# A change to a kernel

A Trainium2 kernel in raw Bass. Each change is traced through the code before it is run; then its result is given, and at the end why.

## The inputs

From the reference program:

~~~python
kernel_name = 'mk_hybrid_d2_jaxref_r8_0ae144'
~~~

The reference program's inputs, by name, type and shape:

~~~text
L0_attn_a_hidden_states: float32 [8, 256, 256]
L0_attn_a_Wq: float32 [2048, 256]
L0_attn_a_Wk: float32 [2048, 256]
L0_attn_a_Wv: float32 [2048, 256]
L0_attn_a_Wg: float32 [2048, 256]
L0_attn_a_Wo: float32 [256, 2048]
L0_attn_a_Ws1: float32 [16, 256]
L0_attn_a_Ws2: float32 [1024, 16]
L0_attn_a_bs2: float32 [1024]
L0_attn_a_g_norm_weight: float32 [128]
L0_attn_b_norm_w: float32 [256]
L0_attn_b_in_proj_w: float32 [3072, 256]
L0_attn_b_in_proj_b: float32 [3072]
L0_attn_b_conv_w: float32 [1536, 1, 4]
L0_attn_b_conv_b: float32 [1536]
L0_attn_b_x_proj_w: float32 [3096, 1536]
L0_attn_b_x_proj_b: float32 [3096]
L0_attn_b_A_log: float32 [24]
L0_attn_b_log2_alpha_base: float32 [24]
L0_attn_b_log2_beta: float32 [24]
L0_attn_b_surprise_ema: float32 [24]
L0_attn_b_out_proj_w: float32 [256, 1536]
L0_attn_b_out_proj_b: float32 [256]
L0_attn_b_res_gate: float32 [1]
L0_ffn_w_gate_up: float32 [2048, 256]
L0_ffn_w_proj: float32 [256, 1024]
L1_attn_a_qkv: float32 [256, 768]
L1_attn_a_o_proj: float32 [256, 256]
L1_attn_a_gamma: float32 [256]
L1_attn_a_beta: float32 [256]
L1_attn_b_w_q: float32 [256, 2048]
L1_attn_b_w_kv: float32 [256, 1024]
L1_attn_b_w_dense: float32 [2048, 256]
L1_ffn_gate_w: float32 [64, 256]
L1_ffn_w1: float32 [64, 176, 256]
L1_ffn_w2: float32 [64, 256, 176]
L1_ffn_w3: float32 [64, 176, 256]
L1_ffn_sw1: float32 [352, 256]
L1_ffn_sw2: float32 [256, 352]
L1_ffn_sw3: float32 [352, 256]
~~~

## The kernel

This version passes the check below. Parts that the changes do not touch are left out, as marked.

~~~python
from contextlib import ExitStack
import concourse.bass as bass
from concourse import mybir
F32 = mybir.dt.float32
BF16 = mybir.dt.bfloat16
F32R = mybir.dt.float32r
U32 = mybir.dt.uint32
I32 = mybir.dt.int32
ALU = mybir.AluOpType
ACT = mybir.ActivationFunctionType
AX = mybir.AxisListType
P = 128
BATCH, SEQ, D = 8, 256, 256
TILES = BATCH * SEQ // P
KD = D // P
TPB = SEQ // P
EPS_LN = 1e-5
EPS_F32 = 1.1920929e-07
def ds(i, n):
    return bass.ds(i, n)
class Steps:
    def __init__(self, engine, sem):
        self.engine, self.sem, self.base, self.n, self.first = engine, sem, 0, 0, 0
# ... lines 24 to 27 left out
    def wait(self, n):
        self.engine.wait_ge(self.sem, self.base + n)
# ... lines 30 to 43 left out
def pipelined(engine, rounds, step, per_round=None, steps=None):
# ... lines 45 to 58 left out
class Scope:
    def __init__(self, nc, layer):
        self.nc, self.layer, self.stack, self.sems = nc, layer, ExitStack(), []
# ... lines 62 to 68 left out
    def sb(self, name, shape, dt=F32):
        return self.stack.enter_context(self.nc.sbuf_tensor(f"{self.layer}_{name}", shape, dt))
    def ps(self, name, shape, dt=F32):
        return self.stack.enter_context(self.nc.psum_tensor(f"{self.layer}_{name}", shape, dt))
    def sem(self, name):
        self.sems.append(self.nc.alloc_semaphore(name=f"{self.layer}_{name}"))
        return self.sems[-1]
class SharedParts:
    def __init__(self, sync, gate_up, project, tanh, hidden, keep, store, all_stored, turns, gate, rounds, tiles, chunks):
# ... lines 78 to 85 stand in the diff
    def __init__(self, s):
        self.x = s.sb("x", [P, TILES, D])
        self.xT = s.sb("xT", [P, KD, TILES * P])
        self.ident = s.sb("ident", [P, P])
        self.upper = s.sb("upper", [P, P])
        self.ones = s.sb("ones", [P, P])
        self.minus_half = s.sb("minus_half", [P, TILES])
        self.ssm_norm_w, self.gamma, self.beta = (s.sb(n, [P, KD]) for n in ("ssm_norm_w", "gamma", "beta"))
def setup_block(nc, g, a, x_in, load=None):
    with Scope(nc, "setup") as s:
        loaded, made, own = s.sem("x_loaded"), s.sem("constants_made"), s.sem("pool_steps")
        with nc.Block() as block:
            @block.sync
            def _(sp):
                for h in range(4):
                    t = slice(h * TILES // 4, (h + 1) * TILES // 4)
# ... lines 102 to 119 left out
NT = TILES // 2
def norm_block(nc, g, layer, second=None, scale=None, bias=None, residual=False, keep=None, load=None, make=None, then=None, early=None):
    halves = range(2)
    ring, behind = 4, 3
    POOL_TILES = 6
    with Scope(nc, f"{layer}_norm") as s:
        stats = s.sb("stats", [P, TILES, 6])
        work = s.sb("work", [P, 9, TILES])
        xr = None if keep is not None else [s.sb(f"xr{i}", [P, D]) for i in range(ring)]
        ps = [s.ps(f"ps{i}", [P, KD, P]) for i in range(ring)] if then is None else then.turns
        stats_ready, dve_steps = s.sem("stats_ready"), s.sem("dve_steps")
        var_ready, rstd_ready, pool_steps = s.sem("var_ready"), s.sem("rstd_ready"), s.sem("pool_steps")
        xr_ready, turned, stored, kept_ready, added, added_late = (
            s.sem(n) for n in ("xr_ready", "turned", "stored", "kept_ready", "added", "added_late"))
        mean, ve, rstd, ratio, rstd2, both, shift = (work[:, i, :] for i in range(7))
        tmp, tmp2 = work[:, 7, :], work[:, 8, :]
        def normed(t):
            return keep[:, t, :] if keep is not None else xr[t % ring][:]
        with nc.Block() as block:
            @block.sync
# ... lines 140 to 146 stand in the diff
                st = Steps(dve, dve_steps)
                V = nc.vector
                def collect(h):
                    for t in range(h * NT, (h + 1) * NT):
                        V.bn_stats(stats[:, t, :], g.x[:, t, :]).then_inc(stats_ready, 1)
                def variance(h):
                    c = slice(h * NT, (h + 1) * NT)
                    dve.wait_ge(stats_ready, (h + 1) * NT)
                    st.mark(V.tensor_tensor(tmp[:, c], stats[:, c, 1], stats[:, c, 4], ALU.subtract))
# ... lines 156 to 165 left out
                def apply(h):
                    r = both if second is not None else rstd
                    dve.wait_ge(rstd_ready, h + 1)
                    for t in range(h * NT, (h + 1) * NT):
                        if keep is None:
                            wait(dve, turned, t - ring + 1)
                        V.tensor_scalar(normed(t), g.x[:, t, :], mean[:, t:t + 1], r[:, t:t + 1],
                                        ALU.subtract, ALU.mult).then_inc(xr_ready, 1)
# ... lines 174 to 179 left out
                if residual:
                    dve.wait_ge(kept_ready, 2)
                    for t in range(POOL_TILES, TILES):
                        dve.wait_ge(xr_ready, t + 1)
                        V.tensor_scalar(g.x[:, t, :], g.x[:, t, :], ratio[:, t:t + 1], shift[:, t:t + 1],
                                        ALU.mult, ALU.subtract).then_inc(added_late, 1)
                    dve.wait_ge(added_late, TILES - POOL_TILES)
# ... lines 187 to 189 left out
            def _(pool):
# ... lines 191 to 194 left out
                half = g.minus_half[:, 0:NT]
                def scales(h):
                    c = slice(h * NT, (h + 1) * NT)
                    pool.wait_ge(var_ready, h + 1)
                    if second is None:
                        G.tensor_tensor(rstd[:, c], ve[:, c], half, ALU.pow).then_inc(rstd_ready, 1)
# ... lines 201 to 209 left out
                if residual:
# ... lines 211 to 213 left out
                    for t in range(POOL_TILES):
                        pool.wait_ge(xr_ready, t + 1)
                        G.tensor_scalar(g.x[:, t, :], g.x[:, t, :], ratio[:, t:t + 1], shift[:, t:t + 1],
                                        ALU.mult, ALU.subtract).then_inc(added, 1)
                    pool.wait_ge(added, POOL_TILES)
                if then:
                    then.gpsimd(pool)
            @block.tensor
# ... lines 222 to 235 stand in the diff
                    then.tensor(pe)
            @block.scalar
            def _(act):
                if early:
                    early.scalar(act)
                for t in range(TILES):
# ... lines 242 to 249 stand in the diff
                                             scale=scale[:, k:k + 1],
                                             bias=0.0 if bias is None else bias[:, k:k + 1]).then_inc(stored, 1)
                act.wait_ge(stored, TILES * KD)
                if then:
                    then.scalar(act)
def wait(engine, sem, value):
    if not (isinstance(value, int) and value <= 0):
        engine.wait_ge(sem, value)
def carry(nc, g, carrier, value):
    scratch, carried = carrier
    wait(nc.gpsimd, carried, value)
    one = g.ones[:, 0:1]
    nc.gpsimd.tensor_tensor(scratch[:], one, one, ALU.add).then_inc(carried, 1)
HA, DA, MA = 16, 128, 64
PAIRS = HA // 2
# ... lines 265 to 293 left out
def prep_attn_a(nc, g, s, w, w_first, wo, ws1, s1, gw, tri, stri, small, big):
    ps = [s.ps(f"ps{i}", [P, 512]) for i in range(2)]
    masked, s1_ready, s1_kept, done = (s.sem(n) for n in ("masked", "s1_ready", "s1_kept", "scaled"))
    with nc.Block() as block:
        @block.gpsimd
        def _(pool):
            nc.gpsimd.memset(s1[:], 1.0).then_inc(masked, 1)
            for i in range(2):
                for j in range(3):
                    nc.gpsimd.tensor_copy(tri[:, i, j, :], (g.ones if j == 1 else g.upper)[:]).then_inc(masked, 1)
# ... lines 304 to 315 left out
        def _(pe):
            pe.wait_ge(small, 96)
            for c in range(4):
                if c >= 2:
                    pe.wait_ge(s1_kept, c - 1)
                for k in range(KD):
                    last = nc.tensor.matmul(ps[c % 2][0:16, :], ws1[:, k, :], g.xT[:, k, c * 512:(c + 1) * 512],
                                            start=(k == 0), stop=(k == KD - 1))
                last.then_inc(s1_ready, 1)
        @block.scalar
        def _(act):
            act.wait_ge(masked, 7)
            for c in range(4):
                act.wait_ge(s1_ready, c + 1)
                nc.scalar.activation(s1[0:16, c * 512:(c + 1) * 512], ps[c % 2][0:16, :], ACT.Copy).then_inc(s1_kept, 1)
            act.wait_ge(s1_kept, 4)
def attn_a_block(nc, g, a, s, w, wo, ws2, s1, cos, sin, tri, stri):
    two = range(2)
    def ring(name, n, shape, dt=F32):
        return [s.sb(f"{name}{i}", shape, dt) for i in range(n)]
    xh, xl = (s.sb(f"x_{n}", [P, KD, TOKENS], F32R) for n in ("high", "low"))
# ... lines 337 to 340 left out
    th = ring("th", 2, [P, 2, DA])
# ... lines 342 to 352 left out
    minus_half = g.minus_half[:, 0:2 * TPB].rearrange("p (u t) -> p u t", u=2)
# ... lines 354 to 357 left out
    S = s.ps("S", [P, TPB, P])
    Y = s.ps("Y", [P, 512])
    T = Y[:, 0:SEQ]
    (x_high, x_low, w_high, w_low) = (s.sem(n) for n in ("x_high", "x_low", "w_high", "w_low"))
    w_staged = [s.sem(f"w_staged{i}") for i in two]
    slots_out, q_out, k_out, vg_out, sc_out, ok_out, sums_out, esT_out, qvT_out, w2_out, o_out, ogT_out, y_out = (
        s.sem(n) for n in ("slots_out", "q_out", "k_out", "vg_out", "sc_out", "ok_out", "sums_out", "esT_out", "qvT_out",
                           "w2_out", "o_out", "ogT_out", "y_out"))
    clipped, q_roped, k_roped, gs_kept, sc_masked, nmax_ready, enz_ready, qv_ready, w2_masked, og_ready, y_added = (
        s.sem(n) for n in ("clipped", "q_roped", "k_roped", "gs_kept", "sc_masked", "nmax_ready", "enz_ready", "qv_ready",
                           "w2_masked", "og_ready", "y_added"))
    es_ready, vg_kept, esT_kept, ex_ready, qvT_kept, oss_ready, ogT_high, ogT_low, wo_high, wo_low = (
        s.sem(n) for n in ("es_ready", "vg_kept", "esT_kept", "ex_ready", "qvT_kept", "oss_ready", "ogT_high", "ogT_low", "wo_high", "wo_low"))
    on_ready, eps_set, osse_ready, rstd_ready, dve_steps = (s.sem(n) for n in ("on_ready", "eps_set", "osse_ready", "rstd_ready", "dve_steps"))
    rounds = BATCH * PAIRS
# ... lines 373 to 377 left out
    with nc.Block() as block:
        @block.sync
        def _(sp):
            for c in range((PAIRS - 1) * CHUNKS):
                wait(sp, w_low, c - 1)
                at_ = PAIR_W + c * P
                sp.dma_start(stage[c % 2][:], a["w_qkvg"][:, at_:at_ + P].rearrange("(k p) n -> p k n", p=P)).then_inc(w_staged[c % 2], 16)
        @block.tensor
        def _(pe):
# ... lines 387 to 389 left out
            def step(n, front, mid, late, last_):
# ... lines 391 to 399 left out
                def project(out, at_, done):
                    for c in two:
                        for k in range(KD):
                            for i, j in PARTS:
                                last = mm(out[:, c, :], w[j][:, pr % 2, k, at_ + c * P:at_ + (c + 1) * P],
                                          x[i][:, k, t0:t0 + SEQ], start=(k + i + j == 0), stop=(k == KD - 1 and j == 1))
                    last.then_inc(done, 1)
# ... lines 407 to 724 left out
        def _(pool):
            G = nc.gpsimd
            def split_w(c):
                pr, at_ = c // CHUNKS + 1, (c % CHUNKS) * P
                high, low = (w[i][:, pr % 2, :, at_:at_ + P] for i in two)
# ... lines 730 to 747 left out
H_FF = 4 * D
GROUP = 64
def ternary_block(nc, g, layer, w_gate_up, w_proj, guT, wpT):
# ... lines 751 to 759 left out
    two = range(2)
    with Scope(nc, layer) as s:
# ... lines 762 to 768 left out
        ps = [s.ps(f"ps{i}", [P, W]) for i in two]
        loaded = [s.sem(f"loaded{i}") for i in range(3)]
        cast, abs_ready, sign_ready, hat_ready, quantised, out_ready, turned, stored, steps = (s.sem(n) for n in (
# ... lines 772 to 776 left out
        with nc.Block() as block:
            @block.sync
            def _(sp):
                for r, (source, u, _) in enumerate(whole):
                    wait(sp, cast, r - 2)
                    sp.dma_start(w32[r % 3][:].rearrange("p (u n) -> p u n", u=u), source).then_inc(loaded[r % 3], 16)
            @block.scalar
            def _(act):
                F = nc.scalar.activation
                def keep(r):
                    _, u, to = whole[r]
                    act.wait_ge(turned, r + 1)
                    F(to, ps[r % 2][:].rearrange("p (u k n) -> p u k n", u=u, n=P), ACT.Copy).then_inc(stored, 1)
                def start(r):
# ... lines 791 to 793 left out
                    F(wb[i][:], w32[r % 3][:], ACT.Copy).then_inc(cast, 1)
# ... lines 795 to 799 left out
                for r in range(groups):
# ... lines 801 to 804 left out
                    F(w_out[r % 2][:], wq[r % 2][:], ACT.Copy).then_inc(out_ready, 1)
# ... lines 806 to 808 left out
                act.wait_ge(stored, groups)
            @block.vector
            def _(dve):
                st = Steps(dve, steps)
                V = nc.vector
                for r in range(groups):
# ... lines 815 to 825 left out
                    st.done(V.tensor_tensor(diff[i][:], hat[i][:], wb[i][:], ALU.subtract))
                    wait(dve, out_ready, r - 1)
                    V.tensor_tensor(wq[i][:], wb[i][:], diff[i][:], ALU.add).then_inc(quantised, 1)
            @block.tensor
            def _(pe):
                for r in range(groups):
                    pe.wait_ge(out_ready, r + 1)
                    wait(pe, stored, r - 1)
# ... lines 834 to 840 stand in the diff
    rounds = TOKENS // NT
# ... lines 842 to 992 stand in the diff
LN2 = 0.6931471805599453
HB = BATCH // 2
HT, HTILES = HB * SEQ, HB * TPB
def bcast(ap, n):
    return ap.rearrange("(a n) -> a n", a=1).to_broadcast([P, n])
def ssm_layer(nc, g, a):
    norm_block(nc, g, "ssm", second=EPS_F32, scale=g.ssm_norm_w, residual=True)
    for half in range(2):
        with Scope(nc, f"ssm{half}") as s:
            xm = [s.sb(f"x_inner_{n}", [P, CM, HT], F32R) for n in ("high", "low")]
            tab = HeadTable(s)
            weights = ScanWeights(a, s)
            with Scope(nc, f"ssm{half}_conv") as f:
                conv_block(nc, g, a, f, xm, half, tab, weights)
            scan_block(nc, g, a, s, xm, tab, half, weights)
class HeadTable:
    def __init__(self, s):
        self.dm = s.sb("dm", [P, HTILES, 2 * HM])
        self.values = s.sb("head_values", [P, 4, HM])
        self.coef = s.sb("coef", [P, HM])
        self.ab = s.sb("alpha_base", [P, 2, HM])
BOUNDS = (0, 5, 10, CM)
KG = len(BOUNDS) - 1
class ScanWeights:
    def __init__(self, a, s):
# ... lines 1018 to 1045 left out
def conv_block(nc, g, a, s, xm, half, tab, weights):
    two = range(2)
    PAD = 3
    NT = 512
    RW, RA = 3, 3
# ... lines 1051 to 1055 left out
    acc = [s.sb(f"acc{i}", [P, HB, SEQ]) for i in range(RA)]
    th = [s.sb(f"th{i}", [P, HB, SEQ]) for i in two]
    xg = [s.sb(f"xg{i}", [P, HB, SEQ]) for i in two]
    ps = [[s.ps(f"ps{i}{t}", [P, NT]) for t in two] for i in two]
# ... lines 1060 to 1073 left out
    with nc.Block() as block:
# ... lines 1075 to 1097 left out
        def _(pe):
            def project(c):
                pe.wait_ge(w_loaded[c % RW], 16 * (c // RW + 1))
                for t in two:
                    wait(pe, ps_kept, 2 * (c - 2) + t + 1)
                    at = half * HT + t * NT
                    for k in range(KD):
                        last = nc.tensor.matmul(ps[c % 2][t][:], w[c % RW][:, k, :], g.xT[:, k, at:at + NT],
                                                start=(k == 0), stop=(k == KD - 1))
                    last.then_inc(ps_out, 1)
# ... lines 1108 to 1165 left out
        def _(pool):
            for i in two:
                nc.gpsimd.memset(xp[i][:, :, 0:PAD], 0.0).then_inc(padded, 1)
            nc.gpsimd.memset(bt[:], 0.0).then_inc(zeroed, 1)
# ... lines 1170 to 1223 left out
    two = range(2)
# ... lines 1225 to 1239 left out
    BC, xt, gz = par("BC", [P, 2, SEQ]), par("xt", [P, TPB, P]), par("gz", [P, TPB, P])
    sq = par("sq", [P, 2, SEQ])
    t1, t2 = (sq[1][:, h, 0:HTILES * HM].rearrange("p (t n) -> p t n", n=HM) for h in two)
    zt, zth = s.sb("zt", [P, TPB, P]), s.sb("zth", [P, TPB, P])
    ssq, inv = s.sb("ssq", [P, 2, TPB, 2]), s.sb("inv", [P, 2, TPB, 2])
# ... lines 1245 to 1265 left out
    rounds = CM * HB
    def run(engine, step, per_round=None, steps=None):
# ... lines 1268 to 1580 left out
    def __init__(self, nc, g, s, wqkv, wo, w_scores, w_values, loaded):
        self.nc, self.g, self.wqkv, self.wo, self.loaded = nc, g, wqkv, wo, loaded
        self.out = (w_scores, w_values)
        self.wT = [s.sb(f"w_{n}_turned", [P, 2, D]) for n in "qkv"]
        self.T = [s.ps(f"T{i}", [P, 2, D]) for i in range(3)]
        self.W = s.ps("W", [P, 2, D])
        self.turned, self.turned_kept, self.product_out, self.product_kept = (s.sem(n) for n in (
            "turned", "turned_kept", "product_out", "product_kept"))
# ... lines 1589 to 1606 left out
    def scalar(self, act):
        F = self.nc.scalar.activation
        for i in range(3):
            act.wait_ge(self.turned, i + 1)
            F(self.wT[i][:], self.T[i][:], ACT.Copy).then_inc(self.turned_kept, 1)
        for n, scale in enumerate((D ** -0.5, 1.0)):
            act.wait_ge(self.product_out, n + 1)
            F(self.out[n][:], self.W[:], ACT.Copy, scale=scale).then_inc(self.product_kept, 1)
        act.wait_ge(self.product_kept, 2)
# ... lines 1616 to 1637 left out
    two = range(2)
# ... lines 1639 to 1649 left out
    (a_out, a_kept, v_out, v_kept, s_out, max_ready, exp_ready, exT_out, exT_kept, rs_ready, y_out, y_added) = (s.sem(n) for n in (
        "a_out", "a_kept", "v_out", "v_kept", "s_out", "max_ready", "exp_ready", "exT_out", "exT_kept", "rs_ready",
        "y_out", "y_added"))
# ... lines 1653 to 1759 left out
NE, TOPK, CAP, HE = 64, 6, 128, 176
HS = 2 * HE
TOKENS = BATCH * SEQ
SUMS = 2
def moe_layer(nc, g, a, layer, dram, out=None):
# ... lines 1765 to 1777 left out
    def __init__(self, nc, a, s):
        self.nc, self.a = nc, a
        self.w13 = [s.sb(f"w13_{i}", [P, KD, 2 * HE]) for i in range(WEIGHTS)]
        self.w2 = [s.sb(f"w2_{i}", [W2_ROWS, 2, D]) for i in range(WEIGHTS)]
        self.loaded = [s.sem(f"w_loaded{i}") for i in range(WEIGHTS)]
# ... lines 1783 to 1786 left out
def route_parts(nc, g, a, s, xn, xn_rows, x_rows, idx, weights):
    U = TILES // 2
    two = range(2)
# ... lines 1790 to 1805 left out
     found_ready, moved, merged_ready, merged_turned, idx_ready) = (s.sem(n) for n in (
         "loaded", "pads", "made", "scores_ready", "stored", "logits_out", "max_ready", "exp_ready", "mask_ready",
         "mask_turned", "val_ready", "found_ready", "moved", "merged_ready", "merged_turned", "idx_ready"))
    dve_steps = s.sem("dve_steps")
    shared = shared_expert(nc, g, a, s)
# ... lines 1811 to 1827 left out
    def gpsimd(pool):
        G = nc.gpsimd
        G.memset(zrow[:], 0.0).then_inc(made, 1)
        G.iota(order[:], pattern=[[-1, U * P]], base=TOKENS, channel_multiplier=0,
               allow_small_or_imprecise_dtypes=True).then_inc(made, 1)
        pool.wait_ge(made, 2)
        G.iota(slot[:], pattern=[[0, 1]], base=0, channel_multiplier=1,
               allow_small_or_imprecise_dtypes=True).then_inc(made, 1)
    def logits(pe, t):
# ... lines 1837 to 1857 left out
    def keep_logits(act, t):
# ... lines 1859 to 1866 left out
        mm, tr = nc.tensor.matmul, nc.tensor.transpose
# ... lines 1868 to 1884 left out
    def scalar(act):
        F = nc.scalar.activation
        keep_logits(act, TILES - 1)
        exps(act, 1)
        for j in range(shared.chunks):
            shared.tanh(act, 0, j)
        for c in range(shared.rounds):
            for u in range(shared.tiles):
                shared.keep(act, c, u)
                if u < shared.chunks and c + 1 < shared.rounds:
                    shared.tanh(act, c + 1, u)
    def vector(dve):
        st = Steps(dve, dve_steps)
        V = nc.vector
# ... lines 1899 to 1947 left out
        for r in two:
            half = slice(r * 512, (r + 1) * 512)
            V.tensor_tensor(val[0][:, half], R[r][:], order[:, half], ALU.mult).then_inc(val_ready, 1)
# ... lines 1951 to 1953 left out
        dve.wait_ge(found_ready, 1)
        dve.wait_ge(moved, 1)
        V.scalar_tensor_tensor(out=merged[:], in0=R[0][0:NE, 0:CAP][:, ::-1], scalar=float(U * P), in1=found[0:NE, :],
                               op0=ALU.subtract, op1=ALU.max).then_inc(merged_ready, 1)
        dve.wait_ge(merged_turned, 1)
        st.done(V.tensor_scalar(filler[:], R[1][:, 0:NE], 0.0, slot[:, 0:1], ALU.is_equal, ALU.mult))
# ... lines 1960 to 1966 stand in the diff
    CH, UT = len(parts), NT // P
    w13 = s.sb("sw13", [P, KD, 2 * HS])
    w2 = s.sb("sw2", [P, 3, D])
    hT = [s.sb(f"shared_hT{i}", [P, CH, NT]) for i in range(2)]
    th = [s.sb(f"shared_tanh{i}", [P, NT]) for i in range(2)]
    sg = [s.sb(f"shared_silu{i}", [P, NT]) for i in range(2)]
    gate = [s.ps(f"shared_gate{i}", [P, NT]) for i in range(2)]
    up = [s.ps(f"shared_up{i}", [P, NT]) for i in range(2)]
    y = [s.ps(f"shared_y{i}", [P, D]) for i in range(2)]
    loaded, silu_ready, gateup_ready, tanh_ready, h_ready, y_ready, y_kept = (s.sem(f"shared_{n}") for n in (
        "loaded", "silu_ready", "gateup_ready", "tanh_ready", "h_ready", "y_ready", "y_kept"))
    y_stored = [s.sem(f"shared_y_stored{i}") for i in range(2)]
    kept = [s.sb(f"shared_kept{i}", [P, UT, D]) for i in range(2)]
    rounds = TILES // UT
    turns = [bank[:, 0:D].rearrange("p (k n) -> p k n", n=P) for bank in y + up]
# ... lines 1982 to 1985 left out
    def gate_up(pe, c, j):
        at, size = parts[j]
        n = c * CH + j
        pe.wait_ge(loaded, 64)
        wait(pe, h_ready, n - 1)
        for bank, first in ((gate[n % 2], at), (up[n % 2], HS + at)):
            for k in range(KD):
                last = nc.tensor.matmul(bank[0:size, :], w13[:, k, first:first + size], g.xT[:, k, c * NT:(c + 1) * NT],
                                        start=(k == 0), stop=(k == KD - 1))
        last.then_inc(gateup_ready, 1)
    def project(pe, c, u):
        n = c * UT + u
        pe.wait_ge(h_ready, (c + 1) * CH)
        wait(pe, y_kept, n - 1)
        for j, (at, size) in enumerate(parts):
            last = nc.tensor.matmul(y[n % 2][:], hT[c % 2][0:size, j, u * P:(u + 1) * P], w2[0:size, j, :],
                                    start=(j == 0), stop=(j == CH - 1))
        last.then_inc(y_ready, 1)
    def tanh(act, c, j):
# ... lines 2005 to 2007 left out
        wait(act, silu_ready, n - 1)
        nc.scalar.activation(th[n % 2][0:size, :], gate[n % 2][0:size, :], ACT.Tanh, scale=0.5).then_inc(tanh_ready, 1)
    def hidden(dve, c, j):
        at, size = parts[j]
        n = c * CH + j
        dve.wait_ge(tanh_ready, n + 1)
        wait(dve, h_ready, n - 1)
        nc.vector.scalar_tensor_tensor(out=sg[n % 2][0:size, :], in0=th[n % 2][0:size, :], scalar=1.0,
                                       in1=gate[n % 2][0:size, :], op0=ALU.add, op1=ALU.mult).then_inc(silu_ready, 1)
        dve.wait_ge(silu_ready, n + 1)
        wait(dve, y_ready, (c - 1) * UT)
        nc.vector.tensor_tensor(hT[c % 2][0:size, j, :], sg[n % 2][0:size, :], up[n % 2][0:size, :], ALU.mult).then_inc(h_ready, 1)
    def keep(act, c, u):
# ... lines 2021 to 2023 left out
        nc.scalar.activation(kept[c % 2][:, u, :], y[n % 2][:], ACT.Copy, scale=0.5).then_inc(y_kept, 1)
    def store(sp, c, rows):
        sp.wait_ge(y_kept, (c + 1) * UT)
        sp.dma_start(rows[c * NT:(c + 1) * NT, :].rearrange("(t p) d -> p t d", p=P), kept[c % 2][:]).then_inc(y_stored[c % 2], 16)
# ... lines 2028 to 2030 left out
    return SharedParts(sync=sync, gate_up=gate_up, project=project, tanh=tanh, hidden=hidden, keep=keep, store=store,
                       all_stored=all_stored, turns=turns, gate=gate,
                       rounds=rounds, tiles=UT, chunks=CH)
def experts_block(nc, g, a, layer, xn_rows, idx, x_rows, weights):
    GATHERED, OUTS = 8, 4
    two = range(2)
    HH = HE // 2
    with Scope(nc, layer) as s:
        w13, w2, w_loaded = weights.w13, weights.w2, weights.loaded
        xe = [s.sb(f"xe{i}", [P, D + NE]) for i in range(GATHERED)]
        hh = [s.sb(f"hh{u}", [P, HE]) for u in two]
        xeT = [s.sb(f"xeT{u}", [P, KD, P]) for u in two]
        th = [s.sb(f"th{u}", [P, HE]) for u in two]
        sg = [s.sb(f"sg{u}", [P, HE]) for u in two]
# ... lines 2045 to 2051 left out
        stored = [s.sem(f"stored{i}") for i in range(OUTS)]
# ... lines 2053 to 2055 left out
        with nc.Block() as block:
            @block.sync
            def _(sp):
                for e in range(WEIGHTS, NE):
                    sp.wait_ge(y_out, e - WEIGHTS + 1)
                    weights.load(e)
                for i in range(OUTS):
                    sp.wait_ge(stored[i], 16 * (NE // OUTS))
# ... lines 2064 to 2085 left out
            def _(pe):
# ... lines 2087 to 2093 left out
                def gate_up(e):
                    pe.wait_ge(w_loaded[e % WEIGHTS], 32 * (e // WEIGHTS + 1))
                    pe.wait_ge(x_kept, e + 1)
                    wait(pe, hh_ready, e - 1)
                    for k in range(KD):
                        last = mm(H[e % 2][:], xeT[e % 2][:, k, :], w13[e % WEIGHTS][:, k, :], start=(k == 0), stop=(k == KD - 1))
                    last.then_inc(h_out, 1)
# ... lines 2101 to 2106 left out
                def project(e):
                    pe.wait_ge(w_kept, e + 1)
                    wait(pe, y_kept, e - 1)
                    for i in two:
                        last = mm(Yp[e % 2][:], hT[e % 2][:, i, :], w2[e % WEIGHTS][0:HH, i, :], start=(i == 0), stop=(i == 1))
                    last.then_inc(y_out, 1)
# ... lines 2113 to 2169 left out
def sum_block(nc, g, layer, x_rows, out=None):
    QT = TILES // 4
    with Scope(nc, layer) as s:
        part = [s.sb(f"part{i}", [P, TILES, D]) for i in range(SUMS - 1)]
        summed, stored = s.sem("summed"), s.sem("stored")
# ... lines 2175 to 2190 left out
            def _(dve):
                for q in range(4):
                    dve.wait_ge(loaded[q], 16 * SUMS)
                    for i in range(SUMS - 1):
                        wait(dve, summed, q * (SUMS - 1) + i if i else 0)
                        at = slice(q * QT, (q + 1) * QT)
                        nc.vector.tensor_tensor(g.x[:, at, :], g.x[:, at, :], part[i][:, at, :], ALU.add).then_inc(summed, 1)
HG, NG, DG = 16, 4, 128
# ... lines 2199 to 2222 left out
def gqa_block(nc, g, s, wq, wkv, wd, neg, idb, loaded, made):
    two, heads = range(2), range(HPG)
# ... lines 2225 to 2227 left out
    w_high, w_low, x_high, x_split = (s.sem(n) for n in ("w_high", "w_low", "x_high", "x_split"))
# ... lines 2229 to 2246 left out
    k_out, k_kept, v_out, v_kept, y_out, y_added = (s.sem(n) for n in (
        "k_out", "k_kept", "v_out", "v_kept", "y_out", "y_added"))
    dve_steps, act_steps = s.sem("dve_steps"), s.sem("act_steps")
    rounds = BATCH * NG
# ... lines 2251 to 2253 left out
    with nc.Block() as block:
# ... lines 2255 to 2426 left out
        def _(dve):
# ... lines 2428 to 2434 left out
            def round_(n, back, front):
# ... lines 2436 to 2453 left out
                def split_wd():
                    at = slice(n * HPG, (n + 1) * HPG)
                    dve.wait_ge(wd_high, n + 1)
                    V.tensor_tensor(wds[1][:, at], wd[:, at], wds[0][:, at], ALU.subtract).then_inc(wd_low, 1)
# ... lines 2458 to 2473 left out
                if n % NG == NG - 1:
                    b = n // NG
                    dve.wait_ge(y_out, b + 1)
                    xt = g.x[:, b * TPB:(b + 1) * TPB, :]
                    V.tensor_tensor(xt, xt, Y[:], ALU.add).then_inc(y_added, 1)
            run(round_)
            dve.wait_ge(y_added, BATCH)
        @block.gpsimd
        def _(pool):
            for b in range(BATCH):
                x, to = g.xT[:, :, b * SEQ:(b + 1) * SEQ], xc[b % 2]
                wait(pool, k_out, (b - 1) * NG)
                nc.gpsimd.tensor_copy(to[0][:], x).then_inc(x_high, 1)
                pool.wait_ge(x_high, b + 1)
                nc.gpsimd.tensor_tensor(to[1][:], x, to[0][:], ALU.subtract).then_inc(x_split, 1)
LAYERS = ("L0_attn_a", "L0_ffn", "L0_attn_b", "L0_ffn2", "L1_attn_a", "L1_ffn", "L1_attn_b", "L1_ffn2")
def build(nc, a, out, layers=LAYERS):
    with Scope(nc, "all") as s:
# ... lines 2492 to 2501 left out
        for layer in ("L0_ffn", "L0_attn_b", "L0_ffn2"):
            if layer not in layers:
                continue
            if layer == "L0_attn_b":
                ssm_layer(nc, g, a)
                continue
            with Scope(nc, f"{layer}_weights") as f:
                guT = f.sb("guT", [P, KD, 2 * H_FF], F32R)
                wpT = f.sb("wpT", [P, H_FF // P, D], F32R)
                moved = f.sem("weights_moved")
                again = layer == "L0_ffn2" and "L0_ffn" in layers
                def reload(pool):
                    for t, r in zip((guT, wpT), (gu_rows, wp_rows)):
                        pool.dma_start(t[:].rearrange("p a c -> p (a c)"), r).then_inc(moved, 16)
                def keep(pool):
                    for t, r in zip((guT, wpT), (gu_rows, wp_rows)):
# ... lines 2518 to 2525 stand in the diff
            moe_layer(nc, g, a, "moe1", (xn_rows, sums))
        if "L1_attn_b" in layers:
            gqa_layer(nc, g, a)
        if "L1_ffn2" in layers:
            moe_layer(nc, g, a, "moe2", (xn_rows, sums), out)
def lay_out(inputs):
# ... lines 2532 to 2591 left out
~~~

## The check

Each version is built for the chip and then run in the instruction-level simulator with its race detector on. The run must end, and the outputs must be finite and agree with the reference within bounds. A version can fail by a data race, a semaphore race, a deadlock, NaN or inf, wrong values, a read of memory that it has not written, or a refusal by the build. The simulator fills memory that was never written with NaN and refuses most reads of bytes that still belong to an earlier tile. The race detector takes semaphore waits and drains, with what follows from them, as order. Queue order serves between TensorE's matmuls and transposes, except in the row-tile case below; on another engine it does not order a compute instruction's write after an earlier compute instruction's read, whatever the distance. It also counts as data races, when nothing orders them, two engines on one PSUM bank and 32-partition quadrant, reads included; two matmuls from different row tiles of one tiling mode into one bank and quadrant; and two Pool instructions in which different Q7 cores both read or both write the same 16 partitions, the cores being counted from each operand's start partition. A wait on an engine's compute instruction covers its earlier compute instructions. Most reads of SBUF or PSUM bytes last written under another tensor's name are refused, padding included.

## Change 1, to the kernel above

~~~diff
--- before.py
+++ after.py
@@ -78,8 +78,9 @@
         self.sync, self.gate_up, self.project, self.tanh = sync, gate_up, project, tanh
         self.hidden, self.keep, self.store, self.all_stored = hidden, keep, store, all_stored
         self.turns, self.gate, self.rounds, self.tiles, self.chunks = turns, gate, rounds, tiles, chunks
-class RouteParts:
-    def __init__(self, turns, sync, gpsimd, logits, keep_logits, tensor, scalar, vector):
+class StageParts:
+    def __init__(self, turns, gpsimd, tensor, scalar, vector, sync=None, logits=None, keep_logits=None, quarter=None):
+        self.quarter = quarter
         self.turns, self.sync, self.gpsimd, self.logits, self.keep_logits = turns, sync, gpsimd, logits, keep_logits
         self.tensor, self.scalar, self.vector = tensor, scalar, vector
 class Shared:
@@ -140,7 +141,7 @@
             def _(sp):
                 if load:
                     load(sp)
-                if then:
+                if then and then.sync:
                     then.sync(sp)
             @block.vector
             def _(dve):
@@ -222,14 +223,15 @@
             def _(pe):
                 if early:
                     early.tensor(pe)
-                for t in range(TILES if then is None else TILES + behind + 2):
+                with_logits = then and then.logits
+                for t in range(TILES + behind + 2 if with_logits else TILES):
                     if t < TILES:
                         pe.wait_ge(xr_ready, t + 1)
                         wait(pe, stored, (t - ring + 1) * KD)
                         for k in range(KD):
                             last = nc.tensor.transpose(ps[t % ring][:, k, :], normed(t)[:, k * P:(k + 1) * P], g.ident[:])
                         last.then_inc(turned, 1)
-                    if then and t >= behind:
+                    if with_logits and t >= behind:
                         pe.wait_ge(stored, min(t - behind + 1, TILES) * KD)
                         then.logits(pe, t - behind)
                 if then:
@@ -242,8 +244,11 @@
                     act.wait_ge(turned, t + 1)
                     if scale is None:
                         nc.scalar.activation(g.xT[:, :, t * P:(t + 1) * P], ps[t % ring][:], ACT.Copy).then_inc(stored, KD)
-                        if then and t >= behind:
+                        if then and then.logits and t >= behind:
                             then.keep_logits(act, t - behind)
+                        if then and then.quarter and t % 4 == 3:
+                            act.wait_ge(stored, (t + 1) * KD)
+                            then.quarter(act, t // 4)
                         continue
                     for k in range(KD):
                         nc.scalar.activation(g.xT[:, k, t * P:(t + 1) * P], ps[t % ring][:, k, :], ACT.Identity,
@@ -834,7 +839,7 @@
                     for k in range(W // P):
                         last = nc.tensor.transpose(ps[r % 2][:, k * P:(k + 1) * P], w_out[r % 2][:, k * P:(k + 1) * P], g.ident[:])
                     last.then_inc(turned, 1)
-def ternary_ffn_block(nc, g, layer, guT, wpT, moved, again):
+def ternary_ffn_parts(nc, g, s, guT, wpT, moved, again):
     NT = 512
     CH = H_FF // P
     NU = NT // P
@@ -842,151 +847,150 @@
     STEPS = rounds * CH
     LATE = 2
     two = range(2)
-    with Scope(nc, layer) as s:
-        xh, xl = s.sb("x_high", [P, KD, TOKENS], F32R), s.sb("x_low", [P, KD, TOKENS], F32R)
-        hh = [s.sb(f"h_high{i}", [P, CH, NT], F32R) for i in two]
-        hl = [s.sb(f"h_low{i}", [P, CH, NT], F32R) for i in two]
-        th, sg = ([s.sb(f"{n}{i}", [P, NT]) for i in two] for n in ("tanh", "silu"))
-        h, sq = ([s.sb(f"{n}{i}", [P, NT]) for i in range(3)] for n in ("h", "h_square"))
-        acc = [s.sb(f"square_sum{i}", [P, NT]) for i in two]
-        ssum, inv = ([s.sb(f"{n}{i}", [P, NU]) for i in two] for n in ("ssum", "inv"))
-        gate = [s.ps(f"gate{i}", [P, NT]) for i in range(3)]
-        up = [s.ps(f"up{i}", [P, NT]) for i in two]
-        y = [s.ps(f"y{i}", [P, D]) for i in two]
-        ss = s.ps("ss", [P, NU])
-        (x_high, x_low, gate_out, up_out, tanh_ready, silu_ready, h_ready, high_ready, squared, low_ready, summed, ss_out,
-         ssum_ready, inv_ready, y_half, y_added) = (s.sem(n) for n in (
-             "x_high_ready", "x_low_ready", "gate_out", "up_out", "tanh_ready", "silu_ready", "h_ready", "high_ready", "squared",
-             "low_ready", "summed", "ss_out", "ssum_ready", "inv_ready", "y_half", "y_added"))
-        def halves_before(n):
-            return 2 * NU * n
-        def sums_to(b):
-            return b // CH * (CH - 1) + b % CH
-        with nc.Block() as block:
-            @block.tensor
-            def _(pe):
-                mm = nc.tensor.matmul
-                def gate_up(i):
-                    m, j = i // CH, i % CH
-                    if j == 0:
-                        pe.wait_ge(x_low, m + 1)
-                    wait(pe, silu_ready, i - 2)
-                    for k in range(KD):
-                        for part in (xh, xl):
-                            last = mm(gate[i % 3][:], guT[:, k, j * P:(j + 1) * P], part[:, k, m * NT:(m + 1) * NT],
-                                      start=(k == 0 and part is xh), stop=(k == KD - 1 and part is xl))
-                    last.then_inc(gate_out, 1)
-                    wait(pe, h_ready, i - 1)
-                    for k in range(KD):
-                        for part in (xh, xl):
-                            last = mm(up[i % 2][:], guT[:, k, H_FF + j * P:H_FF + (j + 1) * P], part[:, k, m * NT:(m + 1) * NT],
-                                      start=(k == 0 and part is xh), stop=(k == KD - 1 and part is xl))
-                    last.then_inc(up_out, 1)
-                def sum_squares(n):
-                    pe.wait_ge(summed, (n + 1) * (CH - 1))
-                    wait(pe, ssum_ready, n)
-                    for u in range(NU):
-                        last = mm(ss[:, u:u + 1], acc[n % 2][:, u * P:(u + 1) * P], g.ones[:, 0:1], start=True, stop=True)
-                    last.then_inc(ss_out, 1)
-                def project(i):
-                    n, u, half = i // CH, (i % CH) // 2, i % 2
-                    if i % CH == 0:
-                        pe.wait_ge(low_ready, (n + 1) * CH)
-                    if half == 0:
-                        wait(pe, y_added, n * NU + u - 1)
-                    for j in range(half * CH // 2, (half + 1) * CH // 2):
-                        for part in (hh[n % 2], hl[n % 2]):
-                            last = mm(y[u % 2][:], part[:, j, u * P:(u + 1) * P], wpT[:, j, :],
-                                      start=(j == 0 and part is hh[n % 2]), stop=(j == CH - 1 and part is hl[n % 2]))
-                    last.then_inc(y_half, 1)
-                if again:
-                    pe.wait_ge(moved, 32)
-                for i in range(STEPS + CH + LATE):
-                    if i < STEPS:
-                        gate_up(i)
-                    b = i - CH - LATE
-                    if b >= 0:
-                        project(b)
-                        if b % CH == 0:
-                            sum_squares(b // CH)
-            @block.scalar
-            def _(act):
-                F = nc.scalar.activation
-                for c in range(rounds):
-                    F(xh[:, :, c * NT:(c + 1) * NT], g.xT[:, :, c * NT:(c + 1) * NT], ACT.Copy).then_inc(x_high, 1)
-                for i in range(STEPS + 1):
-                    if i < STEPS:
-                        act.wait_ge(gate_out, i + 1)
-                        wait(act, silu_ready, i - 1)
-                        F(th[i % 2][:], gate[i % 3][:], ACT.Tanh, scale=0.5).then_inc(tanh_ready, 1)
-                    b = i - 1
-                    if b >= 0:
-                        m, j = b // CH, b % CH
-                        act.wait_ge(h_ready, b + 1)
-                        wait(act, y_half, halves_before(m - 2) + 2 * NU - (1 if j < CH // 2 else 0))
-                        F(hh[m % 2][:, j, :], h[b % 3][:], ACT.Copy).then_inc(high_ready, 1)
-                        if b >= 3:
-                            wait(act, summed, sums_to(b - 3 if (b - 3) % CH else b - 2))
-                        F(sq[b % 3][:], h[b % 3][:], ACT.Square).then_inc(squared, 1)
-            @block.gpsimd
-            def _(pool):
-                for n in range(rounds):
-                    pool.wait_ge(ssum_ready, n + 1)
-                    wait(pool, y_added, (n - 1) * NU)
-                    nc.gpsimd.tensor_tensor(inv[n % 2][:], ssum[n % 2][:], g.minus_half[:, 0:NU], ALU.pow).then_inc(inv_ready, 1)
-                pool.wait_ge(moved, 32)
-            @block.vector
-            def _(dve):
-                V = nc.vector
-                def low(b):
-                    m, j = b // CH, b % CH
-                    dve.wait_ge(high_ready, b + 1)
-                    wait(dve, y_half, halves_before(m - 2) + 2 * NU - (1 if j < CH // 2 else 0))
-                    V.tensor_tensor(hl[m % 2][:, j, :], h[b % 3][:], hh[m % 2][:, j, :], ALU.subtract).then_inc(low_ready, 1)
-                def add_square(b):
-                    m, j = b // CH, b % CH
-                    if j == 0:
-                        return
-                    dve.wait_ge(squared, b + 1)
-                    wait(dve, summed, m * (CH - 1) + j - 1)
-                    if j == 1:
-                        wait(dve, ss_out, m - 1)
-                    V.tensor_tensor(acc[m % 2][:], sq[(b - 1) % 3][:] if j == 1 else acc[m % 2][:], sq[b % 3][:],
-                                    ALU.add).then_inc(summed, 1)
-                for c in range(rounds):
-                    dve.wait_ge(x_high, c + 1)
-                    V.tensor_tensor(xl[:, :, c * NT:(c + 1) * NT], g.xT[:, :, c * NT:(c + 1) * NT],
-                                    xh[:, :, c * NT:(c + 1) * NT], ALU.subtract).then_inc(x_low, 1)
-                for i in range(STEPS + CH + LATE):
-                    b = i - CH - LATE
-                    if i < STEPS:
-                        dve.wait_ge(tanh_ready, i + 1)
-                        wait(dve, h_ready, i - 1)
-                        V.scalar_tensor_tensor(out=sg[i % 2][:], in0=th[i % 2][:], scalar=1.0, in1=gate[i % 3][:],
-                                               op0=ALU.add, op1=ALU.mult).then_inc(silu_ready, 1)
-                    if 1 <= i <= STEPS:
-                        low(i - 1)
-                    if i < STEPS:
-                        dve.wait_ge(up_out, i + 1)
-                        dve.wait_ge(silu_ready, i + 1)
-                        wait(dve, squared, i - 2)
-                        wait(dve, low_ready, i - 2)
-                        V.tensor_tensor(h[i % 3][:], sg[i % 2][:], up[i % 2][:], ALU.mult).then_inc(h_ready, 1)
-                    if 1 <= i <= STEPS:
-                        add_square(i - 1)
-                    if b >= 0 and b % CH == 0:
-                        n = b // CH
-                        dve.wait_ge(ss_out, n + 1)
-                        wait(dve, inv_ready, n - 1)
-                        V.tensor_scalar(ssum[n % 2][:], ss[:], 1.0 / H_FF, 4 * EPS_F32, ALU.mult, ALU.add).then_inc(ssum_ready, 1)
-                    if b >= 0 and b % 2 == 1:
-                        n, u = b // CH, b % CH // 2
-                        xt = g.x[:, n * NU + u, :]
-                        dve.wait_ge(inv_ready, n + 1)
-                        dve.wait_ge(y_half, b + 1)
-                        V.scalar_tensor_tensor(out=xt, in0=y[u % 2][:], scalar=inv[n % 2][:, u:u + 1],
-                                               in1=xt, op0=ALU.mult, op1=ALU.add).then_inc(y_added, 1)
-                dve.wait_ge(y_added, TILES)
+    xh, xl = s.sb("x_high", [P, KD, TOKENS], F32R), s.sb("x_low", [P, KD, TOKENS], F32R)
+    hh = [s.sb(f"h_high{i}", [P, CH, NT], F32R) for i in two]
+    hl = [s.sb(f"h_low{i}", [P, CH, NT], F32R) for i in two]
+    th, sg = ([s.sb(f"{n}{i}", [P, NT]) for i in two] for n in ("tanh", "silu"))
+    h, sq = ([s.sb(f"{n}{i}", [P, NT]) for i in range(3)] for n in ("h", "h_square"))
+    acc = [s.sb(f"square_sum{i}", [P, NT]) for i in two]
+    ssum, inv = ([s.sb(f"{n}{i}", [P, NU]) for i in two] for n in ("ssum", "inv"))
+    gate = [s.ps(f"gate{i}", [P, NT]) for i in range(3)]
+    up = [s.ps(f"up{i}", [P, NT]) for i in two]
+    y = [s.ps(f"y{i}", [P, D]) for i in two]
+    ss_bank = s.ps("ss", [P, D])
+    ss = ss_bank[:, 0:NU]
+    (x_high, x_low, gate_out, up_out, tanh_ready, silu_ready, h_ready, high_ready, squared, low_ready, summed, ss_out,
+     ssum_ready, inv_ready, y_half, y_added) = (s.sem(n) for n in (
+         "x_high_ready", "x_low_ready", "gate_out", "up_out", "tanh_ready", "silu_ready", "h_ready", "high_ready", "squared",
+         "low_ready", "summed", "ss_out", "ssum_ready", "inv_ready", "y_half", "y_added"))
+    def halves_before(n):
+        return 2 * NU * n
+    def sums_to(b):
+        return b // CH * (CH - 1) + b % CH
+    turns = [bank[:, 0:D].rearrange("p (k n) -> p k n", n=P) for bank in (y[0], y[1], ss_bank, gate[2])]
+    def tensor(pe):
+        mm = nc.tensor.matmul
+        def gate_up(i):
+            m, j = i // CH, i % CH
+            if j == 0:
+                pe.wait_ge(x_low, m + 1)
+            if i == 2:
+                pe.wait_ge(x_high, rounds)
+            wait(pe, silu_ready, i - 2)
+            for k in range(KD):
+                for part in (xh, xl):
+                    last = mm(gate[i % 3][:], guT[:, k, j * P:(j + 1) * P], part[:, k, m * NT:(m + 1) * NT],
+                              start=(k == 0 and part is xh), stop=(k == KD - 1 and part is xl))
+            last.then_inc(gate_out, 1)
+            wait(pe, h_ready, i - 1)
+            for k in range(KD):
+                for part in (xh, xl):
+                    last = mm(up[i % 2][:], guT[:, k, H_FF + j * P:H_FF + (j + 1) * P], part[:, k, m * NT:(m + 1) * NT],
+                              start=(k == 0 and part is xh), stop=(k == KD - 1 and part is xl))
+            last.then_inc(up_out, 1)
+        def sum_squares(n):
+            pe.wait_ge(summed, (n + 1) * (CH - 1))
+            wait(pe, ssum_ready, n)
+            for u in range(NU):
+                last = mm(ss[:, u:u + 1], acc[n % 2][:, u * P:(u + 1) * P], g.ones[:, 0:1], start=True, stop=True)
+            last.then_inc(ss_out, 1)
+        def project(i):
+            n, u, half = i // CH, (i % CH) // 2, i % 2
+            if i % CH == 0:
+                pe.wait_ge(low_ready, (n + 1) * CH)
+            if half == 0:
+                wait(pe, y_added, n * NU + u - 1)
+            for j in range(half * CH // 2, (half + 1) * CH // 2):
+                for part in (hh[n % 2], hl[n % 2]):
+                    last = mm(y[u % 2][:], part[:, j, u * P:(u + 1) * P], wpT[:, j, :],
+                              start=(j == 0 and part is hh[n % 2]), stop=(j == CH - 1 and part is hl[n % 2]))
+            last.then_inc(y_half, 1)
+        if again:
+            pe.wait_ge(moved, 32)
+        for i in range(STEPS + CH + LATE):
+            if i < STEPS:
+                gate_up(i)
+            b = i - CH - LATE
+            if b >= 0:
+                project(b)
+                if b % CH == 0:
+                    sum_squares(b // CH)
+    def quarter(act, c):
+        nc.scalar.activation(xh[:, :, c * NT:(c + 1) * NT], g.xT[:, :, c * NT:(c + 1) * NT], ACT.Copy).then_inc(x_high, 1)
+    def scalar(act):
+        F = nc.scalar.activation
+        for i in range(STEPS + 1):
+            if i < STEPS:
+                act.wait_ge(gate_out, i + 1)
+                wait(act, silu_ready, i - 1)
+                F(th[i % 2][:], gate[i % 3][:], ACT.Tanh, scale=0.5).then_inc(tanh_ready, 1)
+            b = i - 1
+            if b >= 0:
+                m, j = b // CH, b % CH
+                act.wait_ge(h_ready, b + 1)
+                wait(act, y_half, halves_before(m - 2) + 2 * NU - (1 if j < CH // 2 else 0))
+                F(hh[m % 2][:, j, :], h[b % 3][:], ACT.Copy).then_inc(high_ready, 1)
+                if b >= 3:
+                    wait(act, summed, sums_to(b - 3 if (b - 3) % CH else b - 2))
+                F(sq[b % 3][:], h[b % 3][:], ACT.Square).then_inc(squared, 1)
+    def gpsimd(pool):
+        for n in range(rounds):
+            pool.wait_ge(ssum_ready, n + 1)
+            wait(pool, y_added, (n - 1) * NU)
+            nc.gpsimd.tensor_tensor(inv[n % 2][:], ssum[n % 2][:], g.minus_half[:, 0:NU], ALU.pow).then_inc(inv_ready, 1)
+        pool.wait_ge(moved, 32)
+    def vector(dve):
+        V = nc.vector
+        def low(b):
+            m, j = b // CH, b % CH
+            dve.wait_ge(high_ready, b + 1)
+            wait(dve, y_half, halves_before(m - 2) + 2 * NU - (1 if j < CH // 2 else 0))
+            V.tensor_tensor(hl[m % 2][:, j, :], h[b % 3][:], hh[m % 2][:, j, :], ALU.subtract).then_inc(low_ready, 1)
+        def add_square(b):
+            m, j = b // CH, b % CH
+            if j == 0:
+                return
+            dve.wait_ge(squared, b + 1)
+            wait(dve, summed, m * (CH - 1) + j - 1)
+            if j == 1:
+                wait(dve, ss_out, m - 1)
+            V.tensor_tensor(acc[m % 2][:], sq[(b - 1) % 3][:] if j == 1 else acc[m % 2][:], sq[b % 3][:],
+                            ALU.add).then_inc(summed, 1)
+        for c in range(rounds):
+            dve.wait_ge(x_high, c + 1)
+            V.tensor_tensor(xl[:, :, c * NT:(c + 1) * NT], g.xT[:, :, c * NT:(c + 1) * NT],
+                            xh[:, :, c * NT:(c + 1) * NT], ALU.subtract).then_inc(x_low, 1)
+        for i in range(STEPS + CH + LATE):
+            b = i - CH - LATE
+            if i < STEPS:
+                dve.wait_ge(tanh_ready, i + 1)
+                wait(dve, h_ready, i - 1)
+                V.scalar_tensor_tensor(out=sg[i % 2][:], in0=th[i % 2][:], scalar=1.0, in1=gate[i % 3][:],
+                                       op0=ALU.add, op1=ALU.mult).then_inc(silu_ready, 1)
+            if 1 <= i <= STEPS:
+                low(i - 1)
+            if i < STEPS:
+                dve.wait_ge(up_out, i + 1)
+                dve.wait_ge(silu_ready, i + 1)
+                wait(dve, squared, i - 2)
+                wait(dve, low_ready, i - 2)
+                V.tensor_tensor(h[i % 3][:], sg[i % 2][:], up[i % 2][:], ALU.mult).then_inc(h_ready, 1)
+            if 1 <= i <= STEPS:
+                add_square(i - 1)
+            if b >= 0 and b % CH == 0:
+                n = b // CH
+                dve.wait_ge(ss_out, n + 1)
+                wait(dve, inv_ready, n - 1)
+                V.tensor_scalar(ssum[n % 2][:], ss[:], 1.0 / H_FF, 4 * EPS_F32, ALU.mult, ALU.add).then_inc(ssum_ready, 1)
+            if b >= 0 and b % 2 == 1:
+                n, u = b // CH, b % CH // 2
+                xt = g.x[:, n * NU + u, :]
+                dve.wait_ge(inv_ready, n + 1)
+                dve.wait_ge(y_half, b + 1)
+                V.scalar_tensor_tensor(out=xt, in0=y[u % 2][:], scalar=inv[n % 2][:, u:u + 1],
+                                       in1=xt, op0=ALU.mult, op1=ALU.add).then_inc(y_added, 1)
+        dve.wait_ge(y_added, TILES)
+    return StageParts(turns=turns, gpsimd=gpsimd, tensor=tensor, scalar=scalar, vector=vector, quarter=quarter)
 HM, DM, SM = 24, 64, 64
 DI = HM * DM
 CM = DI // P
@@ -1960,7 +1964,7 @@
         V.scalar_tensor_tensor(out=idx[:], in0=filler[:], scalar=float(TOKENS), in1=R[1][:, 0:NE],
                                op0=ALU.add, op1=ALU.subtract).then_inc(idx_ready, 1)
         dve.wait_ge(idx_ready, 1)
-    return RouteParts(turns=shared.turns, sync=sync, gpsimd=gpsimd, logits=logits, keep_logits=keep_logits, tensor=tensor, scalar=scalar, vector=vector)
+    return StageParts(turns=shared.turns, sync=sync, gpsimd=gpsimd, logits=logits, keep_logits=keep_logits, tensor=tensor, scalar=scalar, vector=vector)
 def shared_expert(nc, g, a, s):
     NT = 512
     parts = [(c * P, min(P, HS - c * P)) for c in range(3)]
@@ -2518,8 +2522,9 @@
                         pool.dma_start(r, t[:].rearrange("p a c -> p (a c)")).then_inc(moved, 16)
                 if not again:
                     ternary_block(nc, g, f"{layer}_quant", a["L0_ffn_w_gate_up"], a["L0_ffn_w_proj"], guT, wpT)
-                norm_block(nc, g, layer, make=reload if again else keep)
-                ternary_ffn_block(nc, g, layer, guT, wpT, moved, again)
+                with Scope(nc, layer) as q:
+                    ffn = ternary_ffn_parts(nc, g, q, guT, wpT, moved, again)
+                    norm_block(nc, g, layer, make=reload if again else keep, then=ffn)
         if "L1_attn_a" in layers:
             small_attn_layer(nc, g, a)
         if "L1_ffn" in layers:
~~~

### Trace

1. Hunks in order.
 - `RouteParts` becomes `StageParts`. `sync`, `logits`, `keep_logits` and `quarter` default to None.
 - norm SP: `then.sync` is called only if it is present.
 - norm PE: the trip count is 21 only with logits, else 16. The logits branch is guarded by `with_logits`.
 - norm ACT: `keep_logits` is guarded. At t = 3, 7, 11, 15 there is a wait on `stored` and then `then.quarter`.
 - ffn: Scope and Block are removed and the bodies become functions. `ss` becomes a view of `ss_bank` [P,256]. `turns` is built from y0, y1, ss_bank, gate2. `gate_up(2)` gains `pe.wait_ge(x_high, rounds)`. The four ACT high-part copies move into `quarter`.
 - route: rename only.
 - build: the ffn parts are created in Scope `q`, and norm_block runs inside it with `then=ffn`.

2. Constructor and guards. The route return passes all old fields by keyword, with `quarter` None, so moe keeps 16+3+2 = 21 trips, `keep_logits` and `sync`. The ffn return passes turns, gpsimd, tensor, scalar, vector and quarter. Its `sync` is None, and `if then and then.sync` covers that. With `then` None, `with_logits` is None and the trip count is 16, as before. The printed uses leave no call of a None.

3. Does NT mix up? norm uses the module value TILES//2 = 8. `ternary_ffn_parts` binds NT = 512 locally and `quarter` closes over that. quarter(0) covers columns 0:512, which is tiles 0 to 3. quarter(3) covers 1536:2048, tiles 12 to 15. These agree with `t % 4 == 3` and `t // 4`.

4. PSUM space. gate takes 3 tensors, up 2, y 2 and ss 1, so eight tensors, each at most 2 KiB. norm with `then` allocates none. Could two 1 KiB tensors share one bank? The passing norm writes `ps[t+1]` on PE while ACT reads `ps[t]`, both 1 KiB, and this would be a counted bank race if they shared. So each has its own bank: eight of eight, the same number as before. The view [P,2,128] is 1 KiB and fits.

5. SBUF. Global: 16384+16384+3·512+64+24 = 34392. Weights: 16384+8192 = 24576. ffn: xh and xl 32768, hh 32768, hl 32768, th/sg 8192, h/sq 12288, acc 4096, ssum/inv 64, together 122944. norm on top: 384+576+4·1024 = 5056. The sum is 186968 bytes against about 212992 usable in the Trainium skill's SBUF page. Lines 2492–2501 are unseen, but the growth is 5 KiB and about 25 KiB remain. Semaphores: 16+11+1 live in these scopes, a small number against the 256 on the core, of which some are reserved. Names use the prefixes `L0_ffn_` and `L0_ffn_norm_` with distinct tails.

6. PE in the norm phase. Tile t goes to turns[t%4]: t=0 y0, 1 y1, 2 ss_bank, 3 gate2, 4 y0 after stored ≥ 2, 15 gate2 after stored ≥ 24. ACT adds 2 per tile, so stored ≥ 2(t-3) means that tile t-4 has been read. The last transpose needs 24, which ACT reaches without anything from the ffn part.

7. PE then enters `tensor`. gate_up(0) waits x_low ≥ 1 and writes gate0 and up0, banks which norm never uses. ACT may still be reading turns for tiles 12 to 15: y0, y1, ss, gate2. The banks are different, so no collision. gate_up(1) uses gate1 and up1, again different banks. gate_up(2) writes gate2: has ACT finished reading tile 15? `pe.wait_ge(x_high, rounds)` needs 4, and the fourth increment is by quarter(3), issued after `act.wait_ge(stored, 32)`. That covers every ACT read of the turns.

8. y0, y1 and ss. project(0) is issued at i = 10, after gate_up(2) on the same PE queue and hence behind x_high ≥ 4; it also waits low_ready ≥ 8. sum_squares(0) comes later and waits summed ≥ 7. Both write after ACT's reads. Between the PE transposes and these matmuls, both TensorE, queue order serves, and all are full-array row tiles.

9. Accumulation bits. The transposes leave bits set in y, ss and gate2. The first matmul into each has start=True: for gate2 `k == 0 and part is xh`, for y `j == 0`, for ss every column. Per the Trainium skill's PSUM page that clears the bank's bits and overwrites. In ss, clearing the bits of earlier columns does not clear their data, and nothing adds to them later. DVE reads only `ss[:]`, the four written columns.

10. xT to xh on ACT. The copy for t=3 increments stored to 8. `act.wait_ge(stored, (t + 1) * KD)` waits for 8, then quarter(0) reads columns 0:512. For t=7 the value is 16, for t=15 it is 32. So the same-engine read after write has its wait. Later ACT writes of xT touch columns from 512 on, disjoint from quarter 0's read.

11. DVE: `dve.wait_ge(x_high, c + 1)` precedes the subtract, which reads xT and xh of quarter c. x_high c+1 follows ACT's own wait on stored, so xT is also ordered. PE waits x_low ≥ m+1, which carries x_high. ACT writing quarter 1 of xh beside PE reading quarter 0 touches disjoint columns, and the increments all come from one engine.

12. The block boundary is gone: what about g.x? DVE reads it in `bn_stats` and `apply`, and at the end writes `out=xt` there. A same-engine write after read needs more than queue order. Chain: apply increments xr_ready, PE waits 16 before its last transpose, later matmuls increment y_half, and DVE waits y_half ≥ b+1 before writing. bn_stats is waited for through `stats_ready`. Pool touches g.x only with residual, which is not set here. Ordered.

13. Deadlock? ACT: transposes, quarters, then `scalar` waits gate_out 1. PE produces it after x_low 1, from DVE after x_high 1. DVE reaches `vector` only after its apply loop, which waits turned up to 12, from PE transposes that need stored and the xr_ready of earlier tiles. gate_up(2) needs x_high 4, which ACT has issued before entering `scalar`. At i=0 ACT waits only for gate_out 1, so no loop closes. Pool does its scales, then waits ssum_ready. The DVE call of `then.vector` falls in unseen lines 187–189; moe uses the same hook.

14. Weights. keep reads guT while PE reads it too, two reads. reload writes guT, and `if again: pe.wait_ge(moved, 32)` precedes gate_up(0). Pool waits moved 32 at the end. The place where `make` is called is unseen, but the DMAs it starts keep these waits.

15. The xr tiles on PE and DVE keep `turned`. The ffn scratch (th, sg, h, sq, acc) is separately allocated, since norm's Scope opens inside q, so live norm buffers do not overlap it.

16. Weighing: no fault is found in the printed lines. The riskiest new access is gate_up(2) writing gate[2] while ACT could still be reading tile 15 there. The x_high ≥ 4 wait closes it. What risk remains is in unseen lines. The forecast is a pass.

Verdict before the run: it passes the check (chance of passing: 90 in 100).

### Result

The version passed the check. It also gave the right result on a Trainium2 chip.

## Why change 1 passed

A near version failed with a data race:

~~~text
PsumBankConflict: PSUM bank conflict (core 0): Activation READ(L0_ffn_gate2) and the earlier PE WRITE(L0_ffn_gate2) both use PSUM bank 2, partitions 0-31, and nothing orders them: the earlier instruction is PE instruction #5579 and engine Activation is only synchronized with PE instructions through #5560.
Prior Instruction I-15128 :  PE Matmult out=[dt.float32@L0_ffn_gate2_set:[[512, 128], [1, 512]]] in=[dt.float32r@L0_ffn_x_high_set+2048:[[4096, 128], [1, 512]], dt.float32r@L0_ffn_weights_guT_set+2304:[[4096, 128], [1, 128]]] start_tensor_calc=False stop_tensor_calc=False tile_size=(128, 128) tile_position=(0, 0) 
[cut]
~~~

From that version to this one:

~~~diff
--- before.py
+++ after.py
@@ -875,4 +875,6 @@
             if j == 0:
                 pe.wait_ge(x_low, m + 1)
+            if i == 2:
+                pe.wait_ge(x_high, rounds)
             wait(pe, silu_ready, i - 2)
             for k in range(KD):
~~~

The easiest place to break is `gate[2]`. `turns` lends it to the norm's transposes of tiles 3, 7, 11 and 15, and `gate_up(2)` writes the same bank as `gate[i % 3]`. In the FFN functions, `pe.wait_ge(x_low, m + 1)` asks for only 1 at m = 0. That follows `quarter` 0, and it does not cover ACT's read of tile 15. `wait(pe, silu_ready, i - 2)` is void at i = 2.

The line that holds is `if i == 2: pe.wait_ge(x_high, rounds)`. The fourth increment comes from `quarter` at t = 15, after `act.wait_ge(stored, (t + 1) * KD)` with value 32, so every ACT read of the four banks is done.

The near version lacks only that line. Its PE write reads `guT_set+2304` (k = 1, j = 2) and `x_high_set+2048` (k = 1, m = 0), which is the third gate matmul of `gate_up(2)`. `gate_up(0)` and `gate_up(1)` hold 16 matmuls, and 5560 + 16 + 3 = 5579, so #5560 is likely tile 15's last transpose. The ACT read is likely tile 15's copy, though the message does not name that instruction.

The rule, one PSUM bank and quadrant for one engine at a time unless ordered, stands in the message and the check. The Trainium skill's PSUM page gives it for the chip too. The near version on a chip: not run.

The trace in hindsight. The forecast was right. Step 7 decided it: it asked whether ACT had finished tile 15 before `gate_up(2)` and closed this with x_high ≥ 4 behind stored ≥ 32. Step 8 carried the same wait on to y0, y1 and ss. The recounted values agree: 186968 bytes, 24 for the last transpose's wait, i = 10 for `project(0)`, and 12 for the last `turned` wait. Step 13 rested on the left-out DVE call of `then.vector`, step 14 on the left-out call of `make`, and step 5 on unseen global allocations. The pass settles these for the simulator. The separate good chip run shows the right result there.

To carry over. When two phases are merged and one borrows the other's PSUM banks, find for each borrowed bank its first write in the later phase, and check that a wait there, or an earlier one on the same engine, covers the last read of the earlier phase by the other engine, not only the first chunk's.
